# A change to a kernel

A Trainium2 kernel in Tile for eight cores. Each change is traced through the code before it is run; then its result is given, and at the end why.

## The inputs

From the reference program:

~~~python
kernel_name = 'mk_adaln_ffn_d1_seqx_r4_4d2ea3'
~~~

The reference program's inputs, by name, type and shape, before any split over the cores:

~~~text
x: bfloat16 [8, 256, 512]
cond_2048: bfloat16 [8, 512]
L0_cond_W_emb: bfloat16 [512, 1024]
L0_cond_b_emb: bfloat16 [1024]
L0_cond_g_norm: bfloat16 [512]
L0_cond_W_qkv: bfloat16 [512, 1536]
L0_cond_g_q: bfloat16 [32]
L0_cond_g_k: bfloat16 [32]
L0_cond_W_out: bfloat16 [512, 512]
L0_ffn_w1: bfloat16 [1408, 512]
L0_ffn_w2: bfloat16 [512, 1408]
L0_ffn_w3: bfloat16 [1408, 512]
~~~

## The kernel

This version passes the check below. Parts that the changes do not touch are left out, as marked.

~~~python
from contextlib import ExitStack
from concourse import mybir
from concourse.kernels.custom_comms.operand import get_peer_info
from concourse.libnrt import ArmIdentity
BF16 = mybir.dt.bfloat16
F16 = mybir.dt.float16
F32 = mybir.dt.float32
I32 = mybir.dt.int32
ALU = mybir.AluOpType
ACT = mybir.ActivationFunctionType
AX = mybir.AxisListType
ENG = mybir.EngineType
CORES = ("core_a", "core_b", "hbm")
GROUPS = [list(range(8))]
MAGIC = 1536.0
NW = 1408 * 512
SAFE_LOGIT = 70.0
CHUNKS = [(0, 0, 8, 44, 0), (1, 0, 8, 44, 352), (2, 0, 5, 88, 704), (2, 5, 3, 88, 1144)]
PIECES = [(0, slice(0, 256)), (0, slice(256, 512)), (1, slice(0, 256)), (1, slice(256, 512))]
def input_shard_spec():
    return {
        "x": (CORES, None, None),
        "cond_2048": (CORES, None),
        "L0_ffn_w1": (CORES, None),
        "L0_ffn_w2": (CORES, None),
        "L0_ffn_w3": (CORES, None),
    }
def kernel(tc, ins, outs):
# ... lines 29 to 35 left out
    with ExitStack() as stack, tc.sbuf_pool(name="c", bufs=1) as cp, \
# ... lines 37 to 41 left out
        cvec = cp.tile([4, 128], BF16, name="cvec")
        nc.scalar.dma_start(out=cvec[:], in_=cond_d[0].rearrange("(a b) -> a b", b=128))
        x_sb = cp.tile([128, 2, 512], BF16, name="x_sb")
        nc.sync.dma_start(out=x_sb[:], in_=x_d[0].rearrange("(t p) d -> p t d", p=128))
        gvec = cp.tile([12, 128], BF16, name="gvec")
        nc.scalar.dma_start(out=gvec[0:4, :], in_=gn_d[:].rearrange("(a b) -> a b", b=128))
        nc.scalar.dma_start(out=gvec[4:12, :], in_=bemb_d[:].rearrange("(a b) -> a b", b=128))
        wemb = cp.tile([128, 4, 1024], BF16, name="wemb")
# ... lines 50 to 52 left out
        wqkv = cp.tile([128, 4, 1536], BF16, name="wqkv")
        wq_r = wqkv_d[:, :].rearrange("(b p) c -> p b c", p=128)
        def load_qk(h):
            for c in range(2):
                cs = slice(c * 512 + h * 256, c * 512 + h * 256 + 256)
                nc.sync.dma_start(out=wqkv[:, :, cs], in_=wq_r[:, :, cs])
        w13s = cp.tile([88, 2, 2, 512], BF16, name="w13s")
        w2s = cp.tile([64, 1408], BF16, name="w2s")
        load_qk(0)
        nc.sync.dma_start(out=w13s[:, 0], in_=w1_d[:, :].rearrange("(i p) d -> p i d", p=88))
        nc.sync.dma_start(out=w13s[:, 1], in_=w3_d[:, :].rearrange("(i p) d -> p i d", p=88))
        load_qk(1)
        nc.sync.dma_start(out=wqkv[:, :, 1024:1536], in_=wq_r[:, :, 1024:1536])
        w2f = cp.tile([128, 704], BF16, name="w2f")
        wout = cp.tile([128, 4, 512], BF16, name="wout")
        def late_loads():
            nc.gpsimd.dma_start(out=w2f[:], in_=w2_d[:, :].flatten().rearrange("(p f) -> p f", p=128))
            nc.gpsimd.dma_start(out=w2s[:], in_=w2_d[:, :])
            nc.gpsimd.dma_start(out=wout[:], in_=wout_d[:, :].rearrange("(b p) c -> p b c", p=128))
        warm = cp.tile([128, 512], BF16, name="warm")
        nc.vector.memset(warm[:], 0.0)
        onesb = cp.tile([128, 128], BF16, name="onesb")
        nc.vector.memset(onesb[:], 1.0)
        ident = cp.tile([128, 128], BF16, name="ident")
        nc.gpsimd.affine_select(out=ident[:], in_=onesb[:], pattern=[[-1, 128]], compare_op=ALU.is_equal,
                                fill=0.0, base=0, channel_multiplier=1)
        qvec = cp.tile([2, 4, 32], BF16, name="qvec")
        nc.gpsimd.dma_start(out=qvec[0:1], in_=gq_d[None, None, :].broadcast_to([1, 4, 32]))
        nc.gpsimd.dma_start(out=qvec[1:2], in_=gk_d[None, None, :].broadcast_to([1, 4, 32]))
        grow = cp.tile([1, 2, 32], BF16, name="grow")
        nc.gpsimd.dma_start(out=grow[:, 0, :], in_=gq_d[None, :])
        nc.gpsimd.dma_start(out=grow[:, 1, :], in_=gk_d[None, :])
        ones = cp.tile([128, 128], F32, name="ones")
        nc.vector.memset(ones[:], 1.0)
        eps6 = cp.tile([128, 1], F32, name="eps6")
        nc.vector.memset(eps6[:], 1e-6)
        magic = cp.tile([128, 1], F32, name="magic")
        nc.vector.memset(magic[:], MAGIC)
        nmagic = cp.tile([128, 1], F32, name="nmagic")
        nc.vector.memset(nmagic[:], -MAGIC)
        ident16 = cp.tile([128, 128], F16, name="ident16")
        nc.gpsimd.tensor_copy(out=ident16[:], in_=ident[:])
        ind = cp.tile([128, 28], BF16, name="ind")
        nc.vector.memset(ind[:], 0.0)
        e4 = cp.tile([128, 4], BF16, name="e4")
        nc.vector.memset(e4[:], 1.0 / 32)
        e5 = cp.tile([128, 4], BF16, name="e5")
        nc.gpsimd.affine_select(out=e5[:], in_=e4[:], pattern=[[-32, 4]], compare_op=ALU.is_ge,
                                fill=0.0, base=0, channel_multiplier=1)
        nc.gpsimd.affine_select(out=ind[:, 12:16], in_=e5[:], pattern=[[32, 4]], compare_op=ALU.is_ge,
                                fill=0.0, base=31, channel_multiplier=-1)
        ones_big = cp.tile([16, 512], F16, name="ones_big")
        nc.vector.memset(ones_big[:], 1.0)
        bc = cp.tile([16, 4, 4, 32], F16, name="bc")
        nc.gpsimd.affine_select(out=bc[:].rearrange("p a b c -> p (a b) c"),
                                in_=ones_big[:].rearrange("p (a c) -> p a c", c=32),
                                pattern=[[-1, 16], [0, 32]],
                                compare_op=ALU.is_equal, fill=0.0, base=0, channel_multiplier=1)
        sums = cp.tile([128, 3], F32, name="sums")
        nc.vector.memset(sums[:], 0.0)
        v_sb = cp.tile([128, 2, 16, 33], BF16, name="v_sb")
        nc.gpsimd.memset(v_sb[:, :, :, 32:33], 1.0)
        nc.scalar.preload_act_table_set("natural_log_exp_and_others")
        def keep_warm(n, pool=None, tag="s"):
            w_ps = (pool or ps).tile([128, 512], F32, name="w_ps", tag=tag)
            for _ in range(n):
                nc.tensor.matmul(w_ps[:], lhsT=warm[:, 0:128], rhs=warm[:], start=True, stop=True)
        keep_warm(8)
        ssq = cp.tile([128, 2], F32, name="ssq")
        xr = cp.tile([128, 2, 512], BF16, name="xr")
        xrs = cp.tile([128, 2], F32, name="xrs")
        xln = cp.tile([128, 2], F32, name="xln")
        junk = wk.tile([128, 2, 512], BF16, name="junk", tag="junk")
        nc.scalar.activation(out=junk[:, 0, :], in_=x_sb[:, 0, :], func=ACT.Square, accum_out=ssq[:, 0:1])
        nc.vector.scalar_tensor_tensor(out=junk[:, 1, :], in0=x_sb[:, 1, :], scalar=1.0, in1=x_sb[:, 1, :],
                                       op0=ALU.mult, op1=ALU.mult, accum_out=ssq[:, 1:2])
        nc.scalar.activation(out=xln[:], in_=ssq[:], func=ACT.Ln, scale=1.0 / 512, bias=eps6[:])
        nc.scalar.activation(out=xrs[:], in_=xln[:], func=ACT.Exp, scale=-0.5)
        c_ps = pt.tile([128, 4], BF16, name="c_ps", tag="t")
        nc.tensor.transpose(c_ps[:], cvec[:], ident[0:4, 0:4])
        keep_warm(1)
        cond_b = cp.tile([128, 4], BF16, name="cond_b")
        nc.vector.tensor_copy(out=cond_b[:], in_=c_ps[:])
        xT_ps = [pt.tile([128, 4, 128], BF16, name="xT_ps", tag="t") for _ in range(2)]
        xT = cp.tile([128, 4, 256], BF16, name="xT")
        xnT = cp.tile([128, 4, 256], BF16, name="xnT")
        ss_ps = [pq.tile([128, 4], F32, name="ss_ps", tag="q") for _ in range(2)]
        def matvec(i):
            for c in range(4):
                for b in range(4):
                    nc.tensor.matmul(ss_ps[i][:, c:c + 1],
                                     lhsT=wemb[:, b, i * 512 + c * 128:i * 512 + (c + 1) * 128],
                                     rhs=cond_b[:, b:b + 1], start=b == 0, stop=b == 3)
        def xflip(t):
            nc.vector.tensor_scalar(out=xr[:, t, :], in0=x_sb[:, t, :], scalar1=xrs[:, t:t + 1], scalar2=None,
                                    op0=ALU.mult)
            for b in range(4):
                nc.tensor.transpose(xT_ps[t][:, b, :], xr[:, t, b * 128:(b + 1) * 128], ident[:])
            if t == 0:
                nc.scalar.copy(out=xT[:, :, 0:128], in_=xT_ps[0][:])
# ... lines 153 to 159 left out
        g_ps = pt.tile([128, 12], BF16, name="g_ps", tag="t")
        nc.tensor.transpose(g_ps[:], gvec[:], ident[0:12, 0:12])
        gb = cp.tile([128, 12], F32, name="gb")
        nc.vector.tensor_copy(out=gb[:], in_=g_ps[:])
        ss = cp.tile([128, 8], F32, name="ss")
        nc.vector.tensor_tensor(out=ss[:, 0:4], in0=ss_ps[0][:], in1=gb[:, 4:8], op=ALU.add)
        nc.vector.tensor_tensor(out=ss[:, 4:8], in0=ss_ps[1][:], in1=gb[:, 8:12], op=ALU.add)
        a_sc = cp.tile([128, 4], F32, name="a_sc")
        nc.vector.scalar_tensor_tensor(out=a_sc[:], in0=ss[:, 0:4], scalar=1.0, in1=gb[:, 0:4],
                                       op0=ALU.add, op1=ALU.mult)
        q_ps = pt.tile([128, 2], BF16, name="q_ps", tag="t")
        nc.tensor.transpose(q_ps[:], qvec[:].rearrange("p a b -> p (a b)"), ident[0:2, 0:2])
        keep_warm(2)
        for b in range(4):
            nc.vector.tensor_scalar(out=xnT[:, b, :], in0=xT[:, b, :], scalar1=a_sc[:, b:b + 1],
                                    scalar2=ss[:, 4 + b:5 + b], op0=ALU.mult, op1=ALU.add)
        gq_b = cp.tile([128, 2], F32, name="gq_b")
        nc.vector.tensor_copy(out=gq_b[:], in_=q_ps[:])
        gqk = cp.tile([128, 1], F32, name="gqk")
        nc.vector.scalar_tensor_tensor(out=gqk[:], in0=gq_b[:, 0:1], scalar=32 ** -0.5, in1=gq_b[:, 1:2],
                                       op0=ALU.mult, op1=ALU.mult)
        gprod = cp.tile([1, 32], F32, name="gprod")
        gmax = cp.tile([1, 1], F32, name="gmax")
        flag = cp.tile([1, 1], I32, name="flag")
        def flag_of():
            nc.vector.tensor_tensor(out=gprod[:], in0=grow[:, 0, :], in1=grow[:, 1, :], op=ALU.mult)
            nc.vector.tensor_reduce(out=gmax[:], in_=gprod[:], axis=AX.X, op=ALU.max, apply_absolute_value=True)
            nc.vector.tensor_scalar(out=flag[:], in0=gmax[:], scalar1=32 ** 0.5, scalar2=SAFE_LOGIT, op0=ALU.mult,
                                    op1=ALU.is_gt)
        def abs_sum(eng, src, col):
            p, n = src.shape
            if eng is nc.scalar:
                junk2 = wk.tile([128, 1024], BF16, name="junk2", tag="junk2")
                nc.scalar.activation(out=junk2[0:p, 0:n], in_=src, func=ACT.Abs, accum_out=sums[0:p, col:col + 1])
            else:
                eng.tensor_reduce(out=sums[0:p, col:col + 1], in_=src, axis=AX.X, op=ALU.add,
                                  apply_absolute_value=True)
        qk_ps, qk_sb, qkn_sb, rms, rstds, pTs, sq_sb, bc_pss = {}, {}, {}, {}, {}, {}, {}, {}
        o_tok = cp.tile([128, 2, 512], BF16, name="o_tok")
        oT = cp.tile([128, 4, 256], BF16, name="oT")
        def proj(g, h):
            if h == 0:
                if g < 2:
                    qk_ps[g] = pq.tile([128, 512], F32, name="qk_ps", tag="q")[:]
                else:
                    qk_ps[g] = pt.tile([128, 512], F32, name="qk_ps2", tag="t")[:]
            for b in range(4):
                nc.tensor.matmul(qk_ps[g][:, h * 256:(h + 1) * 256],
                                 lhsT=wqkv[:, b, h * 512 + g * 128:h * 512 + (g + 1) * 128],
                                 rhs=xnT[:, b, :], start=b == 0, stop=b == 3)
        def evac(g, eng):
            qk_sb[g] = cp.tile([128, 512], BF16, name=f"qk_sb{g}")
            if eng is nc.scalar:
                nc.scalar.copy(out=qk_sb[g][:], in_=qk_ps[g])
            else:
                nc.vector.tensor_copy(out=qk_sb[g][:], in_=qk_ps[g])
        def squares(g):
            sq_sb[g] = wk.tile([128, 512], BF16, name="sq", tag="sq", bufs=4)
            nc.scalar.activation(out=sq_sb[g][:], in_=qk_ps[g], func=ACT.Square)
        def sumsq(g):
            if g == 0:
                rms[0] = ps.tile([128, 2, 512], F32, name="rms_ps", tag="s")[0:16, 0, 0:256]
            elif g == 2:
                rms[1] = pt.tile([16, 256], F32, name="rms_ps2", tag="t")[:]
            for h in range(2):
                o = 12 - 4 * (2 * h + g % 2)
                nc.tensor.matmul(rms[g // 2], lhsT=ind[:, o:o + 16], rhs=sq_sb[g][:, h * 256:(h + 1) * 256],
                                 start=(g % 2 == 0 and h == 0), stop=(g % 2 == 1 and h == 1))
        def rstd_ln(half):
            rstds["ln", half] = wk.tile([16, 256], F32, name="rln", tag="rln")
            nc.scalar.activation(out=rstds["ln", half][:], in_=rms[half], func=ACT.Ln, bias=eps6[0:16, :])
        def rstd_exp(half):
            rstd = cp.tile([16, 256], F16, name=f"rstd{half}")
            nc.scalar.activation(out=rstd[:], in_=rstds["ln", half][:], func=ACT.Exp, scale=-0.5)
            rstds[half] = rstd
        v_pss = {}
        def vproj(t, bs=(0, 1, 2, 3)):
            if bs[0] == 0:
                v_pss[t] = pt.tile([128, 512], F32, name="v_ps2", tag="t")
            for b in bs:
                nc.tensor.matmul(v_pss[t][:], lhsT=xnT[:, b, t * 128:(t + 1) * 128], rhs=wqkv[:, b, 1024:1536],
                                 start=b == 0, stop=b == 3)
        def vevac(t):
            nc.vector.tensor_copy(out=v_sb[:, t, :, 0:32], in_=v_pss[t][:].rearrange("p (h d) -> p h d", d=32))
        def spread(g):
            bc_ps = pq.tile([128, 512], F32, name="bc_ps", tag="q")
            bc_pss[g] = bc_ps
            for h in range(2):
                nc.tensor.matmul(bc_ps[:, h * 256:(h + 1) * 256],
                                 lhsT=bc[:, 2 * h + g % 2].rearrange("p a b -> p (a b)"), rhs=rstds[g // 2][:],
                                 start=True, stop=True)
        def qknorm(g):
            src, scl = qk_sb[g], bc_pss[g]
            qkn = cp.tile([128, 512], BF16, name=f"qkn{g}")
            qkn_sb[g] = qkn
            nc.vector.scalar_tensor_tensor(out=qkn[:, 0:256], in0=src[:, 0:256], scalar=gqk[:, 0:1],
                                           in1=scl[:, 0:256], op0=ALU.mult, op1=ALU.mult)
            nc.vector.tensor_tensor(out=qkn[:, 256:512], in0=src[:, 256:512], in1=scl[:, 256:512], op=ALU.mult)
        s_pss = {}
        def scores(gs, pr, t):
            s_ps = s_pss[gs, pr, t] = ps.tile([128, 2, 2, 2, 128], F32, name="s_ps", tag="s")
            for n, g in enumerate(gs):
                qkn = qkn_sb[g]
                for kt in range(2):
                    for i in range(2):
                        r = 32 * (2 * pr + i)
                        nc.tensor.matmul(s_ps[:, i, n, kt, :],
                                         lhsT=qkn[r:r + 32, 256 + kt * 128:256 + (kt + 1) * 128],
                                         rhs=qkn[r:r + 32, t * 128:(t + 1) * 128], start=True, stop=True)
        def weigh(gs, pr, t):
            k = len(gs)
            pT = wk.tile([128, 2, k, 2, 128], BF16, name=f"pT{k}", tag=f"pT{k}", bufs=8 if k == 1 else 4)
            nc.scalar.activation(out=pT[:].rearrange("p i a k q -> p i (a k q)"),
                                 in_=s_pss[gs, pr, t][:, :, 0:k].rearrange("p i a k q -> p i (a k q)"), func=ACT.Exp)
            for n, g in enumerate(gs):
                pTs["all", g, pr, t] = pT[:, :, n]
                for i in range(2):
                    for kt in range(2):
                        pTs[g, 2 * pr + i, kt, t] = pT[:, i, n, kt, :]
        o_pss, m_pss = {}, {}
        def pv(t, gs, pool, tag):
            if tag == "s":
                both = pool.tile([128, 2, 512], F32, name="o_ps", tag=tag)
                o_ps = both[:, 0, 0:264].rearrange("p (g j d) -> p g j d", g=2, d=33)
                m_pss[1] = both[:, 1, 0:8].rearrange("p (r f) -> p r f", f=1)
            else:
                o_ps = pool.tile([128, len(gs), 4, 33], F32, name="o_ps", tag=tag)[:]
            o_pss[t, gs] = o_ps
            for k, g in enumerate(gs):
                for j in range(4):
                    for kt in range(2):
                        nc.tensor.matmul(o_ps[:, k, j, 0:33], lhsT=pTs[g, j, kt, t], rhs=v_sb[:, kt, 4 * g + j, :],
                                         start=kt == 0, stop=kt == 1)
        rcs = {}
        def invert(t, gs):
            n = len(gs)
            rcs[t, gs] = wk.tile([128, n, 4, 1], F32, name=f"rc{n}", tag=f"rc{n}")
            nc.vector.reciprocal(out=rcs[t, gs][:], in_=o_pss[t, gs][:, :, :, 32:33])
        def normalise(t, gs):
            o_ps, n = o_pss[t, gs], len(gs)
            if (t, gs) not in rcs:
                invert(t, gs)
            rc = rcs[t, gs]
            nc.vector.tensor_tensor(
                out=o_tok[:, t, gs[0] * 128:(gs[-1] + 1) * 128].rearrange("p (j d) -> p j d", d=32),
                in0=o_ps[:, :, :, 0:32].rearrange("p g j d -> p (g j) d"),
                in1=rc[:].rearrange("p g j o -> p (g j) o").broadcast_to([128, 4 * n, 32]), op=ALU.mult)
        def flip(t, gs, eng=None):
            oT_ps = pt.tile([128, len(gs), 128], BF16, name="oT_ps", tag="t")
            for k, g in enumerate(gs):
                nc.tensor.transpose(oT_ps[:, k, :], o_tok[:, t, g * 128:(g + 1) * 128], ident[:])
            dst = oT[:, gs[0]:gs[-1] + 1, t * 128:(t + 1) * 128]
            if eng is nc.scalar:
                nc.scalar.copy(out=dst, in_=oT_ps[:])
            else:
                nc.vector.tensor_copy(out=dst, in_=oT_ps[:])
        def exp_below_max(t, g, pr, s_ps):
            qkn = qkn_sb[g]
            sv = [x.rearrange("p (k q) -> p k q", k=2) for x in s_ps]
            for kt in range(2):
                for i in range(2):
                    r = 32 * (2 * pr + i)
                    nc.tensor.matmul(sv[i][:, kt, :], lhsT=qkn[r:r + 32, 256 + kt * 128:256 + (kt + 1) * 128],
                                     rhs=qkn[r:r + 32, t * 128:(t + 1) * 128], start=True, stop=True)
            mx = wk.tile([128, 2, 128], BF16, name="mx", tag="mx")
            for i in range(2):
                nc.vector.tensor_reduce(out=mx[:, i], in_=sv[i].rearrange("p k q -> p q k"), axis=AX.X, op=ALU.max)
            mxT = wk.tile([128, 8, 32], BF16, name="mxT", tag="mxT")
            nc.vector.transpose(out=mxT[:].rearrange("p a b -> p (a b)"), in_=mx[:].rearrange("p a b -> p (a b)"))
            m4 = wk.tile([128, 8], BF16, name="m4", tag="m4")
            nc.vector.tensor_reduce(out=m4[:], in_=mxT[:], axis=AX.X, op=ALU.max)
            for h in (64, 32):
                up_half = wk.tile([64, 8], BF16, name="up_half", tag="up_half")
                nc.vector.tensor_copy(out=up_half[0:h, :], in_=m4[h:2 * h, :])
                nc.vector.tensor_tensor(out=m4[0:h, :], in0=m4[0:h, :], in1=up_half[0:h, :], op=ALU.max)
            mrep = wk.tile([128, 8, 32], BF16, name="mrep", tag="mrep")
            for b in range(4):
                nc.vector.tensor_copy(out=mrep[32 * b:32 * b + 32], in_=m4[0:32, :, None].broadcast_to([32, 8, 32]))
            mrow = wk.tile([128, 2, 1, 128], BF16, name="mrow", tag="mrow")
            nc.vector.transpose(out=mrow[:].rearrange("p i o q -> p (i o q)"),
                                in_=mrep[:].rearrange("p a b -> p (a b)"))
            low = wk.tile([128, 2, 2, 128], F32, name="low", tag="low")
            for i in range(2):
                nc.vector.tensor_tensor(out=low[:, i], in0=sv[i], in1=mrow[:, i].broadcast_to([128, 2, 128]),
                                        op=ALU.subtract)
            nc.scalar.activation(out=pTs["all", g, pr, t], in_=low[:], func=ACT.Exp)
        def max_fallback(t):
            with tc.If(unsafe > 0, preferred_fallthrough_block=False):
                s_ps = [(pt if t else pq).tile([128, 256], F32, name="sm_ps", tag="t" if t else "q")[:]
                        for _ in range(2)]
                for g in range(4):
                    for pr in range(2):
                        exp_below_max(t, g, pr, s_ps)
        pay13 = [cp.tile([128, 2, 2, 4, 44], BF16, name="pay130"), cp.tile([128, 2, 4, 88], BF16, name="pay131")]
        pay2 = cp.tile([128, 11, 64], BF16, name="pay2")
        wall13 = [cp.tile([128, 8, 2, 4, n], BF16, name=f"wall13{i}") for i, n in enumerate((44, 44, 88))]
        wall2 = cp.tile([128, 8, 11, 64], BF16, name="wall2")
        mean = cp.tile([128, 4], F32, name="mean")
        nmean = cp.tile([128, 4], F32, name="nmean")
        rmean = cp.tile([128, 4], F32, name="rmean")
        every = [cp.tile([128, 8, n], F32, name=f"every{n}") for n in (2, 1)]
        wqs = {}
        def send_sums(i):
            src = sums[:, 0:2] if i == 0 else sums[:, 2:3]
            inc = cc.remote_dma_broadcast_einops(every[i][:], src, remote_sem=cc.sems[4 + i],
                                                 repeat="R p f -> S p R f")
            cc.wait_inc(cc.sems[4 + i], inc, acquire=[every[i][:]])
        def means_sum(i):
            if i == 0:
                m_pss[i] = pt.tile([128, 8, 2], F32, name="m_ps", tag="t")[:]
            nc.tensor.matmul(m_pss[i], lhsT=ones[:], rhs=every[i][:], start=True, stop=True)
        def means(i):
            cs = slice(0, 2) if i == 0 else slice(2, 3)
            if i == 0:
                means_sum(i)
            m_ps = m_pss[i]
            nc.vector.tensor_reduce(out=mean[:, cs], in_=m_ps.rearrange("p r f -> p f r"), axis=AX.X, op=ALU.add)
            nc.vector.tensor_scalar(out=mean[:, cs], in0=mean[:, cs], scalar1=1.0 / NW, scalar2=1e-5, op0=ALU.mult,
                                    op1=ALU.max)
            nc.vector.tensor_scalar(out=nmean[:, cs], in0=mean[:, cs], scalar1=-1.0, scalar2=None, op0=ALU.mult)
            nc.vector.reciprocal(out=rmean[:, cs], in_=mean[:, cs])
        wcls = {}
        def wclip13(i, w):
            if w == 0:
                wcls[i] = wk.tile([88, 2, 512], BF16, name="wcl", tag="wcl")
                wqs[i] = wk.tile([88, 2, 512], F16, name="wq", tag="wq")
            nc.vector.tensor_scalar(out=wcls[i][:, w], in0=w13s[:, w, i], scalar1=mean[0:88, w:w + 1],
                                    scalar2=nmean[0:88, w:w + 1], op0=ALU.min, op1=ALU.max)
        def wround13(i, w, eng):
            eng.tensor_scalar(out=wqs[i][:, w], in0=wcls[i][:, w], scalar1=rmean[0:88, w:w + 1],
                              scalar2=MAGIC, op0=ALU.mult, op1=ALU.add)
        wt_pss = {}
        def wflip13(i):
            wt_ps = wt_pss[i] = pt.tile([128, 2, 4, 88], F16, name="wt_ps", tag="t")
            for w in range(2):
                for b in range(4):
                    nc.tensor.transpose(wt_ps[:, w, b, :], wqs[i][:, w, b * 128:(b + 1) * 128], ident16[0:88, 0:88])
        def wevac13(i, eng):
            wt_ps = wt_pss[i]
            if i == 0:
                dst = pay13[0][:].rearrange("p q w b c -> p q (w b) c")
                src = wt_ps[:].rearrange("p w b (q c) -> p q (w b) c", q=2)
            else:
                dst, src = (z[:].rearrange("p w b c -> p (w b c)") for z in (pay13[1], wt_ps))
            if eng is nc.scalar:
                nc.scalar.activation(out=dst, in_=src, func=ACT.Identity, bias=nmagic[:])
            else:
                nc.vector.tensor_scalar(out=dst, in0=src, scalar1=MAGIC, scalar2=None, op0=ALU.subtract)
        def wquant2():
            wcl2 = cp.tile([64, 1408], BF16, name="wcl2")
            wq2 = cp.tile([64, 2, 8, 88], F16, name="wq2")
            nc.vector.tensor_scalar(out=wcl2[:], in0=w2s[:], scalar1=mean[0:64, 2:3], scalar2=nmean[0:64, 2:3],
                                    op0=ALU.min, op1=ALU.max)
            cl = wcl2[:].rearrange("p (r i c) -> p i r c", i=2, c=88)
            for dst, src in ((wq2[:, 0].rearrange("p r (a c) -> p (r a c)", c=44).rearrange(
                    "p (q r c) -> p q r c", q=2, c=44), cl[:, 0].rearrange("p r (q c) -> p q r c", c=44)),
                    (wq2[:, 1], cl[:, 1])):
                nc.gpsimd.tensor_scalar(out=dst, in0=src, scalar1=rmean[0:64, 2:3], scalar2=MAGIC, op0=ALU.mult,
                                        op1=ALU.add)
            wqs[2] = wq2
        def wflip2():
            wt_ps = pt.tile([128, 11, 64], F16, name="wt2_ps", tag="t")
            src = wqs[2][:].rearrange("p i r c -> p (i r c)")
            for j in range(11):
                nc.tensor.transpose(wt_ps[:, j, :], src[:, j * 128:(j + 1) * 128], ident16[0:64, 0:64])
            nc.scalar.activation(out=pay2[:].rearrange("p j c -> p (j c)"), in_=wt_ps[:].rearrange("p j c -> p (j c)"),
                                 func=ACT.Identity, bias=nmagic[:])
        walls = (*wall13, wall2)
        def send_weight(*ks):
            for k in ks:
                src = (pay13[0][:, 0], pay13[0][:, 1], pay13[1][:], pay2[:])[k]
                dst = walls[k]
                pat = "p r j c -> p r (j c)" if k == 3 else "p r w b c -> p r (w b c)"
                inc = cc.remote_dma_broadcast_einops(dst[:].rearrange(pat), src.rearrange(pat.replace(" r", "")),
                                                     remote_sem=cc.sems[k], repeat="R p f -> S p R f")
                cc.wait_inc(cc.sems[k], inc, acquire=[dst[:]])
        fins = [cp.tile([128, cs.stop - cs.start], BF16, name=f"fin{k}") for k, (_, cs) in enumerate(PIECES)]
        st = [dict(), dict()]
        def outproj(t, i, gs):
            tk = slice(t * 128, (t + 1) * 128)
            if gs[0] == 0:
                if t == 0 and i:
                    y_ps = ps.tile([128, 2, 512], F32, name="y_ps", tag="s")[:, 0, 0:256]
                else:
                    y_ps = pq.tile([128, 256], F32, name="y_ps", tag="q")[:]
                st[t]["y", i] = y_ps
            y_ps = st[t]["y", i]
            for g in gs:
                own = g // 2 == i
                res = y_ps[:, (g % 2) * 128:(g % 2 + 1) * 128]
                if own and g == 3:
                    nc.tensor.matmul(res, lhsT=oT[:, g, tk], rhs=ident[:], start=False, stop=False,
                                     skip_group_check=True)
                nc.tensor.matmul(y_ps, lhsT=oT[:, g, tk], rhs=wout[:, g, i * 256:(i + 1) * 256], start=g == 0,
                                 stop=g == 3)
                if own and g < 3:
                    nc.tensor.matmul(res, lhsT=oT[:, g, tk], rhs=ident[:], start=False, stop=False,
                                     skip_group_check=True)
        def yquant(t):
            y_ps = [st[t]["y", i] for i in range(2)]
            am = wk.tile([128, 2], F32, name="am", tag="am")
            nc.vector.tensor_reduce(out=am[:, 0:1], in_=y_ps[0], axis=AX.X, op=ALU.max, apply_absolute_value=True)
            top = wk.tile([128, 1], F32, name="top", tag="top")
            nc.vector.tensor_scalar(out=top[:], in0=am[:, 0:1], scalar1=1e-5, scalar2=None, op0=ALU.max)
            nc.vector.tensor_reduce(out=am[:, 1:2], in_=y_ps[1], axis=AX.X, op=ALU.max, apply_absolute_value=True)
            dq = wk.tile([128, 1], F32, name="dq", tag="dq")
            nc.vector.tensor_scalar(out=dq[:], in0=am[:, 1:2], scalar1=top[:], scalar2=1.0 / 127, op0=ALU.max,
                                    op1=ALU.mult)
            sc = wk.tile([128, 1], F32, name="sc", tag="sc")
            nc.vector.reciprocal(out=sc[:], in_=dq[:])
            yq = [wk.tile([128, 256], F16, name=f"yq{i}", tag=f"yq{i}") for i in range(2)]
# ... lines 471 to 473 left out
            c13 = wk.tile([128, 2], F32, name="c13", tag="c13")
            nc.vector.tensor_scalar(out=c13[:], in0=mean[:, 0:2], scalar1=dq[:], scalar2=None, op0=ALU.mult)
            st[t].update(c13=c13, yq=yq)
        def floor_of(t):
            c13 = st[t]["c13"]
            floor = wk.tile([128, 2], F32, name="floor", tag="floor")
            nc.vector.reciprocal(out=floor[:, 0:1], in_=c13[:, 1:2])
            nc.vector.tensor_scalar(out=floor[:, 1:2], in0=floor[:, 0:1], scalar1=1e-5 / 127, scalar2=None,
                                    op0=ALU.mult)
            st[t].update(floor=floor)
        def yflip(t):
            yq = st[t]["yq"]
            xq = [wk.tile([128, 2, 128], BF16, name=f"xq{i}", tag=f"xq{i}") for i in range(2)]
            yT_ps = pt.tile([128, 4, 128], F16, name="yT_ps", tag="t")
            for b in range(4):
                nc.tensor.transpose(yT_ps[:, b, :], yq[b // 2][:, (b % 2) * 128:(b % 2 + 1) * 128], ident16[:])
            st[t]["yT"] = yT_ps
            st[t]["xq"] = xq
        def yevac(t):
            xq = st[t]["xq"]
            for i in range(2):
                nc.vector.tensor_scalar(out=xq[i][:], in0=st[t]["yT"][:, 2 * i:2 * i + 2, :], scalar1=MAGIC,
                                        scalar2=127.0, op0=ALU.subtract, op1=ALU.min)
            hh = wk.tile([128, 1409], F32, name="hh", tag="hh")
            hm = wk.tile([128, 4], F32, name="hm", tag="hm")
            st[t].update(hh=hh, hm=hm)
        def up(t, c):
            s = st[t]
            xq = s["xq"]
            k, r0, nr, width, _ = CHUNKS[c]
            h_ps = ps.tile([128, 2, 512], F32, name="h_ps", tag="s")
            for w in range(2):
                for b in range(4):
                    nc.tensor.matmul(h_ps[:, w, 0:nr * width].rearrange("p (r c) -> p r c", r=nr), lhsT=xq[b // 2][:, b % 2, :],
                                     rhs=wall13[k][:, r0:r0 + nr, w, b, :], start=b == 0, stop=b == 3)
            s["h", c] = h_ps
        def up_post(t, c):
            s = st[t]
            c13, hh, hm, h_ps = s["c13"], s["hh"], s["hm"], s["h", c]
            _, _, nr, width, lo = CHUNKS[c]
            n = nr * width
            sg = wk.tile([128, 440], F32, name="sg", tag="sg")
            nc.scalar.activation(out=sg[:, 0:n], in_=h_ps[:, 0, 0:n], func=ACT.Silu, scale=c13[:, 0:1])
            nc.vector.tensor_tensor(out=hh[:, lo:lo + n], in0=h_ps[:, 1, 0:n], in1=sg[:, 0:n], op=ALU.mult)
        def up_max(t, c):
            hh, hm = st[t]["hh"], st[t]["hm"]
            _, _, nr, width, lo = CHUNKS[c]
            n = nr * width
            last = c == 3
            nc.vector.tensor_reduce(out=hm[:, c:c + 1], in_=hh[:, lo:lo + n + last], axis=AX.X, op=ALU.max,
                                    apply_absolute_value=True)
            if c == 2:
                nc.vector.tensor_reduce(out=hh[:, 1408:1409], in_=hm[:, 0:3], axis=AX.X, op=ALU.max)
        def hscale(t):
            s = st[t]
            hd = wk.tile([128, 1], F32, name="hd", tag="hd")
            nc.vector.tensor_scalar(out=hd[:], in0=s["hm"][:, 3:4], scalar1=1.0 / 127, scalar2=s["floor"][:, 1:2],
                                    op0=ALU.mult, op1=ALU.max)
            hf = wk.tile([128, 1], F32, name="hf", tag="hf")
            nc.vector.reciprocal(out=hf[:], in_=hd[:])
            hq = wk.tile([128, 1408], F16, name="hq", tag="hq")
            hT = wk.tile([128, 11, 128], BF16, name="hT", tag="hT")
            s.update(hd=hd, hf=hf, hq=hq, hT=hT)
        def hround(t, eng, lo, hi):
            hq, hh, hf = st[t]["hq"], st[t]["hh"], st[t]["hf"]
            if eng is nc.scalar:
                nc.scalar.activation(out=hq[:, lo:hi], in_=hh[:, lo:hi], func=ACT.Identity, scale=hf[:],
                                     bias=magic[:])
            else:
                nc.vector.tensor_scalar(out=hq[:, lo:hi], in0=hh[:, lo:hi], scalar1=hf[:], scalar2=MAGIC,
                                        op0=ALU.mult, op1=ALU.add)
        def outscale(t):
            ho = wk.tile([128, 1], F32, name="ho", tag="ho")
            nc.vector.tensor_scalar(out=ho[:], in0=st[t]["hd"][:], scalar1=st[t]["c13"][:, 1:2],
                                    scalar2=mean[:, 2:3], op0=ALU.mult, op1=ALU.mult)
            st[t]["ho"] = ho
        def hflip(t, lo, hi, pool=None, tag="t"):
            hq, hT = st[t]["hq"], st[t]["hT"]
            hT_ps = (pool or pt).tile([128, 4, 128], F16, name="hT_ps", tag=tag)
            for j in range(lo, hi):
                nc.tensor.transpose(hT_ps[:, j - lo, :], hq[:, j * 128:(j + 1) * 128], ident16[:])
            nc.vector.tensor_scalar(out=hT[:, lo:hi, :], in0=hT_ps[:, 0:hi - lo, :], scalar1=MAGIC,
                                    scalar2=127.0, op0=ALU.subtract, op1=ALU.min)
        def down(t, lo, hi, cs=slice(0, 512)):
            if lo == 0:
                st[t]["o2", cs.start] = pq.tile([128, 512], F32, name="o2_ps", tag="q")
            rs = slice(cs.start // 64, cs.stop // 64)
            for j in range(lo, hi):
                nc.tensor.matmul(st[t]["o2", cs.start][:, cs].rearrange("p (r c) -> p r c", c=64),
                                 lhsT=st[t]["hT"][:, j, :], rhs=wall2[:, rs, j, :], start=j == 0, stop=j == 10)
        def finish(k, off_dve=False):
            t, cs = PIECES[k]
            if off_dve:
                od = wk.tile([128, 256], F32, name="od", tag="od")
                nc.scalar.activation(out=od[:], in_=st[t]["o2", cs.start][:, cs], func=ACT.Identity,
                                     scale=st[t]["ho"][:])
                nc.gpsimd.tensor_tensor(out=fins[k][:], in0=od[:], in1=x_sb[:, t, cs], op=ALU.add)
                return
            nc.vector.scalar_tensor_tensor(out=fins[k][:], in0=st[t]["o2", cs.start][:, cs], scalar=st[t]["ho"][:],
                                           in1=x_sb[:, t, cs], op0=ALU.mult, op1=ALU.add)
        cc = stack.enter_context(tc.collective(
            replica_groups=GROUPS, shared_outs=[w[:] for w in (*walls, *every)], sems=6))
        proj(0, 0)
        proj(0, 1)
        flag_of()
        abs_sum(nc.scalar, w13s[:, 0].rearrange("p i d -> p (i d)"), 0)
        abs_sum(nc.vector, w13s[:, 1].rearrange("p i d -> p (i d)"), 1)
        send_sums(0)
        late_loads()
        squares(0)
        proj(1, 0)
        proj(1, 1)
        evac(0, nc.vector)
        sumsq(0)
        squares(1)
        evac(1, nc.vector)
        proj(2, 0)
        sumsq(1)
        rstd_ln(0)
        rstd_exp(0)
        proj(2, 1)
        squares(2)
        evac(2, nc.vector)
        proj(3, 0)
        spread(0)
        spread(1)
        proj(3, 1)
        squares(3)
        qknorm(0)
        qknorm(1)
        sumsq(2)
        scores((0,), 0, 0)
        scores((0,), 1, 0)
        weigh((0,), 0, 0)
        sumsq(3)
        rstd_ln(1)
        weigh((0,), 1, 0)
        rstd_exp(1)
        evac(3, nc.vector)
        scores((1,), 0, 0)
        weigh((1,), 0, 0)
        scores((1,), 1, 0)
        weigh((1,), 1, 0)
        vproj(0, (0, 1))
        spread(2)
        spread(3)
        abs_sum(nc.vector, w2f[:], 2)
        send_sums(1)
        qknorm(2)
        qknorm(3)
        vproj(0, (2, 3))
        scores((0, 1), 0, 1)
        weigh((0, 1), 0, 1)
        vproj(1, (0, 1))
        for g in (2, 3):
            for pr in range(2):
                scores((g,), pr, 0)
                weigh((g,), pr, 0)
            if g == 2:
                vproj(1, (2, 3))
        vevac(0)
        vevac(1)
        means(0)
        for w in range(2):
            wclip13(0, w)
            wround13(0, w, nc.vector)
        scores((0, 1), 1, 1)
        unsafe = nc.values_load_multi_w_load_instructions(
            flag[0:1, 0:1], engines=[ENG.PE, ENG.Activation, ENG.DVE], min_val=0, max_val=1)[1][0]
        max_fallback(0)
        weigh((0, 1), 1, 1)
        pv(0, (0, 1), pt, "t")
        pv(0, (2, 3), pq, "q")
        wflip13(0)
        wevac13(0, nc.scalar)
        send_weight(0, 1)
        scores((2, 3), 0, 1)
        weigh((2, 3), 0, 1)
        invert(0, (0, 1))
        normalise(0, (0, 1))
        normalise(0, (2, 3))
        wclip13(1, 0)
        wround13(1, 0, nc.gpsimd)
        flip(0, (0, 1))
        wclip13(1, 1)
        wround13(1, 1, nc.gpsimd)
        flip(0, (2, 3))
        outproj(0, 0, (0, 1))
        outproj(0, 1, (0, 1))
        scores((2, 3), 1, 1)
        weigh((2, 3), 1, 1)
        outproj(0, 0, (2, 3))
        outproj(0, 1, (2, 3))
        max_fallback(1)
        wflip13(1)
        pv(1, (0, 1), pq, "q")
        pv(1, (2, 3), ps, "s")
        yquant(0)
        wevac13(1, nc.scalar)
        send_weight(2)
        yflip(0)
        means_sum(1)
# ... lines 676 to 679 left out
        normalise(1, (2, 3))
        means(1)
        nc.scalar.preload_act_table_set("silu_and_others")
        up(0, 0)
# ... lines 684 to 741 left out
        gats = [cp.tile([128, 8, cs.stop - cs.start], BF16, name=f"gat{k}") for k, (_, cs) in enumerate(PIECES)]
# ... lines 743 to 762 left out
~~~

## The check

Each version is built for the chip and then run in the instruction-level simulator with its race detector on. The run must end, and the outputs must be finite and agree with the reference within bounds. A version can fail by a data race, a semaphore race, a deadlock, NaN or inf, wrong values, a read of memory that it has not written, or a refusal by the build. The simulator fills memory that was never written with NaN and refuses most reads of bytes that still belong to an earlier tile. Tile gives a tile its slot at its first write; tiles of one tag take their slots in the order in which the code first writes them, while other ready work may be reordered; a deadlock over slots is found when the kernel is built.

## Change 1, to the kernel above

~~~diff
--- before.py
+++ after.py
@@ -94,12 +94,20 @@
         nc.gpsimd.tensor_copy(out=ident16[:], in_=ident[:])
         ind = cp.tile([128, 28], BF16, name="ind")
         nc.vector.memset(ind[:], 0.0)
+        e128 = cp.tile([128, 4, 32], BF16, name="e128")
+        nc.vector.memset(e128[:], 1.0 / 32)
         e4 = cp.tile([128, 4], BF16, name="e4")
         nc.vector.memset(e4[:], 1.0 / 32)
         e5 = cp.tile([128, 4], BF16, name="e5")
         nc.gpsimd.affine_select(out=e5[:], in_=e4[:], pattern=[[-32, 4]], compare_op=ALU.is_ge,
                                 fill=0.0, base=0, channel_multiplier=1)
         nc.gpsimd.affine_select(out=ind[:, 12:16], in_=e5[:], pattern=[[32, 4]], compare_op=ALU.is_ge,
+                                fill=0.0, base=31, channel_multiplier=-1)
+        e6 = cp.tile([128, 4, 32], BF16, name="e6")
+        nc.gpsimd.affine_select(out=e6[:], in_=e128[:], pattern=[[-32, 4], [0, 32]], compare_op=ALU.is_ge,
+                                fill=0.0, base=0, channel_multiplier=1)
+        blk = cp.tile([128, 4, 32], BF16, name="blk")
+        nc.gpsimd.affine_select(out=blk[:], in_=e6[:], pattern=[[32, 4], [0, 32]], compare_op=ALU.is_ge,
                                 fill=0.0, base=31, channel_multiplier=-1)
         ones_big = cp.tile([16, 512], F16, name="ones_big")
         nc.vector.memset(ones_big[:], 1.0)
@@ -192,8 +200,8 @@
                 junk2 = wk.tile([128, 1024], BF16, name="junk2", tag="junk2")
                 nc.scalar.activation(out=junk2[0:p, 0:n], in_=src, func=ACT.Abs, accum_out=sums[0:p, col:col + 1])
             else:
-                eng.tensor_reduce(out=sums[0:p, col:col + 1], in_=src, axis=AX.X, op=ALU.add,
-                                  apply_absolute_value=True)
+                nc.vector.tensor_reduce(out=sums[0:p, col:col + 1], in_=src, axis=AX.X, op=ALU.add,
+                                        apply_absolute_value=True)
         qk_ps, qk_sb, qkn_sb, rms, rstds, pTs, sq_sb, bc_pss = {}, {}, {}, {}, {}, {}, {}, {}
         o_tok = cp.tile([128, 2, 512], BF16, name="o_tok")
         oT = cp.tile([128, 4, 256], BF16, name="oT")
@@ -213,21 +221,33 @@
                 nc.scalar.copy(out=qk_sb[g][:], in_=qk_ps[g])
             else:
                 nc.vector.tensor_copy(out=qk_sb[g][:], in_=qk_ps[g])
-        def squares(g):
+        def squares(g, eng):
+            sq_sb[g] = wk.tile([128, 512], BF16, name="sq", tag="sq", bufs=4)
+            eng.tensor_tensor(out=sq_sb[g][:], in0=qk_sb[g][:], in1=qk_sb[g][:], op=ALU.mult)
+        def direct_squares(g):
             sq_sb[g] = wk.tile([128, 512], BF16, name="sq", tag="sq", bufs=4)
             nc.scalar.activation(out=sq_sb[g][:], in_=qk_ps[g], func=ACT.Square)
+        def direct_ln(g):
+            if g == 0:
+                rstds["ms"] = ps.tile([128, 2, 512], F32, name="ms_ps", tag="s")
+            ms_ps = rstds["ms"][:, g, :]
+            nc.tensor.matmul(ms_ps, lhsT=blk[:].rearrange("p a b -> p (a b)"), rhs=sq_sb[g][:], start=True,
+                             stop=True)
+            rstds["ln", g] = wk.tile([128, 512], F32, name="dln", tag="dln")
+            nc.scalar.activation(out=rstds["ln", g][:], in_=ms_ps, func=ACT.Ln, bias=eps6[:])
+        def direct_exp(g):
+            rstds["d", g] = wk.tile([128, 512], F32, name="drs", tag="drs")
+            nc.scalar.activation(out=rstds["d", g][:], in_=rstds["ln", g][:], func=ACT.Exp, scale=-0.5)
         def sumsq(g):
-            if g == 0:
-                rms[0] = ps.tile([128, 2, 512], F32, name="rms_ps", tag="s")[0:16, 0, 0:256]
-            elif g == 2:
-                rms[1] = pt.tile([16, 256], F32, name="rms_ps2", tag="t")[:]
+            if g == 2:
+                rms[1] = pt.tile([16, 256], F32, name="rms_ps", tag="t")
             for h in range(2):
                 o = 12 - 4 * (2 * h + g % 2)
-                nc.tensor.matmul(rms[g // 2], lhsT=ind[:, o:o + 16], rhs=sq_sb[g][:, h * 256:(h + 1) * 256],
-                                 start=(g % 2 == 0 and h == 0), stop=(g % 2 == 1 and h == 1))
+                nc.tensor.matmul(rms[1][:], lhsT=ind[:, o:o + 16], rhs=sq_sb[g][:, h * 256:(h + 1) * 256],
+                                 start=(g == 2 and h == 0), stop=(g == 3 and h == 1))
         def rstd_ln(half):
             rstds["ln", half] = wk.tile([16, 256], F32, name="rln", tag="rln")
-            nc.scalar.activation(out=rstds["ln", half][:], in_=rms[half], func=ACT.Ln, bias=eps6[0:16, :])
+            nc.scalar.activation(out=rstds["ln", half][:], in_=rms[half][:], func=ACT.Ln, bias=eps6[0:16, :])
         def rstd_exp(half):
             rstd = cp.tile([16, 256], F16, name=f"rstd{half}")
             nc.scalar.activation(out=rstd[:], in_=rstds["ln", half][:], func=ACT.Exp, scale=-0.5)
@@ -235,21 +255,21 @@
         v_pss = {}
         def vproj(t, bs=(0, 1, 2, 3)):
             if bs[0] == 0:
-                v_pss[t] = pt.tile([128, 512], F32, name="v_ps2", tag="t")
+                v_pss[t] = (pt if t else pq).tile([128, 512], F32, name="v_ps2", tag="t" if t else "q")
             for b in bs:
                 nc.tensor.matmul(v_pss[t][:], lhsT=xnT[:, b, t * 128:(t + 1) * 128], rhs=wqkv[:, b, 1024:1536],
                                  start=b == 0, stop=b == 3)
         def vevac(t):
             nc.vector.tensor_copy(out=v_sb[:, t, :, 0:32], in_=v_pss[t][:].rearrange("p (h d) -> p h d", d=32))
         def spread(g):
-            bc_ps = pq.tile([128, 512], F32, name="bc_ps", tag="q")
+            bc_ps = (pq if g == 2 else pt).tile([128, 512], F32, name="bc_ps", tag="q" if g == 2 else "t")
             bc_pss[g] = bc_ps
             for h in range(2):
                 nc.tensor.matmul(bc_ps[:, h * 256:(h + 1) * 256],
                                  lhsT=bc[:, 2 * h + g % 2].rearrange("p a b -> p (a b)"), rhs=rstds[g // 2][:],
                                  start=True, stop=True)
         def qknorm(g):
-            src, scl = qk_sb[g], bc_pss[g]
+            src, scl = (qk_ps[g], rstds["d", g]) if g < 2 else (qk_sb[g], bc_pss[g])
             qkn = cp.tile([128, 512], BF16, name=f"qkn{g}")
             qkn_sb[g] = qkn
             nc.vector.scalar_tensor_tensor(out=qkn[:, 0:256], in0=src[:, 0:256], scalar=gqk[:, 0:1],
@@ -268,7 +288,7 @@
                                          rhs=qkn[r:r + 32, t * 128:(t + 1) * 128], start=True, stop=True)
         def weigh(gs, pr, t):
             k = len(gs)
-            pT = wk.tile([128, 2, k, 2, 128], BF16, name=f"pT{k}", tag=f"pT{k}", bufs=8 if k == 1 else 4)
+            pT = wk.tile([128, 2, k, 2, 128], BF16, name=f"pT{k}", tag=f"pT{k}", bufs=12 if k == 1 else 2)
             nc.scalar.activation(out=pT[:].rearrange("p i a k q -> p i (a k q)"),
                                  in_=s_pss[gs, pr, t][:, :, 0:k].rearrange("p i a k q -> p i (a k q)"), func=ACT.Exp)
             for n, g in enumerate(gs):
@@ -390,7 +410,7 @@
                               scalar2=MAGIC, op0=ALU.mult, op1=ALU.add)
         wt_pss = {}
         def wflip13(i):
-            wt_ps = wt_pss[i] = pt.tile([128, 2, 4, 88], F16, name="wt_ps", tag="t")
+            wt_ps = wt_pss[i] = (pt if i else pq).tile([128, 2, 4, 88], F16, name="wt_ps", tag="t" if i else "q")
             for w in range(2):
                 for b in range(4):
                     nc.tensor.transpose(wt_ps[:, w, b, :], wqs[i][:, w, b * 128:(b + 1) * 128], ident16[0:88, 0:88])
@@ -573,82 +593,77 @@
                                            in1=x_sb[:, t, cs], op0=ALU.mult, op1=ALU.add)
         cc = stack.enter_context(tc.collective(
             replica_groups=GROUPS, shared_outs=[w[:] for w in (*walls, *every)], sems=6))
+        def attend(gs, pr, t):
+            scores(gs, pr, t)
+            weigh(gs, pr, t)
+        abs_sum(nc.scalar, w13s[:, 0].rearrange("p i d -> p (i d)"), 0)
         proj(0, 0)
         proj(0, 1)
+        direct_squares(0)
+        proj(1, 0)
+        direct_ln(0)
+        proj(1, 1)
+        abs_sum(nc.vector, w13s[:, 1].rearrange("p i d -> p (i d)"), 1)
         flag_of()
-        abs_sum(nc.scalar, w13s[:, 0].rearrange("p i d -> p (i d)"), 0)
-        abs_sum(nc.vector, w13s[:, 1].rearrange("p i d -> p (i d)"), 1)
         send_sums(0)
         late_loads()
-        squares(0)
-        proj(1, 0)
-        proj(1, 1)
-        evac(0, nc.vector)
-        sumsq(0)
-        squares(1)
-        evac(1, nc.vector)
+        direct_exp(0)
+        direct_squares(1)
         proj(2, 0)
-        sumsq(1)
-        rstd_ln(0)
-        rstd_exp(0)
         proj(2, 1)
-        squares(2)
+        direct_ln(1)
+        direct_exp(1)
+        qknorm(0)
         evac(2, nc.vector)
+        squares(2, nc.vector)
         proj(3, 0)
-        spread(0)
-        spread(1)
         proj(3, 1)
-        squares(3)
-        qknorm(0)
+        attend((0,), 0, 0)
+        attend((0,), 1, 0)
+        evac(3, nc.vector)
+        squares(3, nc.vector)
         qknorm(1)
+        vproj(0, (0, 1))
         sumsq(2)
-        scores((0,), 0, 0)
-        scores((0,), 1, 0)
-        weigh((0,), 0, 0)
+        attend((0,), 0, 1)
+        attend((0,), 1, 1)
         sumsq(3)
         rstd_ln(1)
-        weigh((0,), 1, 0)
         rstd_exp(1)
-        evac(3, nc.vector)
-        scores((1,), 0, 0)
-        weigh((1,), 0, 0)
-        scores((1,), 1, 0)
-        weigh((1,), 1, 0)
-        vproj(0, (0, 1))
+        vproj(0, (2, 3))
+        attend((1,), 0, 0)
+        attend((1,), 1, 0)
+        means(0)
         spread(2)
         spread(3)
-        abs_sum(nc.vector, w2f[:], 2)
-        send_sums(1)
+        wclip13(0, 0)
+        wround13(0, 0, nc.gpsimd)
+        wclip13(0, 1)
+        wround13(0, 1, nc.gpsimd)
+        vproj(1, (0, 1))
+        attend((1,), 0, 1)
         qknorm(2)
+        vproj(1, (2, 3))
+        attend((2,), 0, 0)
+        attend((2,), 1, 0)
         qknorm(3)
-        vproj(0, (2, 3))
-        scores((0, 1), 0, 1)
-        weigh((0, 1), 0, 1)
-        vproj(1, (0, 1))
-        for g in (2, 3):
-            for pr in range(2):
-                scores((g,), pr, 0)
-                weigh((g,), pr, 0)
-            if g == 2:
-                vproj(1, (2, 3))
+        wflip13(0)
+        attend((3,), 0, 0)
+        attend((3,), 1, 0)
         vevac(0)
         vevac(1)
-        means(0)
-        for w in range(2):
-            wclip13(0, w)
-            wround13(0, w, nc.vector)
-        scores((0, 1), 1, 1)
+        scores((1,), 1, 1)
         unsafe = nc.values_load_multi_w_load_instructions(
             flag[0:1, 0:1], engines=[ENG.PE, ENG.Activation, ENG.DVE], min_val=0, max_val=1)[1][0]
         max_fallback(0)
-        weigh((0, 1), 1, 1)
+        wevac13(0, nc.scalar)
+        send_weight(0, 1)
+        weigh((1,), 1, 1)
         pv(0, (0, 1), pt, "t")
         pv(0, (2, 3), pq, "q")
-        wflip13(0)
-        wevac13(0, nc.scalar)
-        send_weight(0, 1)
-        scores((2, 3), 0, 1)
-        weigh((2, 3), 0, 1)
+        attend((2, 3), 0, 1)
+        abs_sum(nc.vector, w2f[:], 2)
+        send_sums(1)
         invert(0, (0, 1))
         normalise(0, (0, 1))
         normalise(0, (2, 3))
@@ -660,8 +675,7 @@
         flip(0, (2, 3))
         outproj(0, 0, (0, 1))
         outproj(0, 1, (0, 1))
-        scores((2, 3), 1, 1)
-        weigh((2, 3), 1, 1)
+        attend((2, 3), 1, 1)
         outproj(0, 0, (2, 3))
         outproj(0, 1, (2, 3))
         max_fallback(1)
~~~

### Trace

1. The hunks, in order.
 - Setup: new `e128`, `e6`, `blk` (bf16 [128,4,32], 256 B per partition each).
 - `abs_sum`: the non-scalar branch now names `nc.vector`.
 - `squares` now multiplies `qk_sb[g]`. New `direct_squares`, `direct_ln` (PSUM tag "s", wk tag "dln") and `direct_exp` (wk tag "drs").
 - `sumsq` and `rstd_ln` serve only the second half, through `rms[1]` in tag "t".
 - `vproj(0)` moves to "q"; `spread(3)` moves to "t"; `qknorm` takes `qk_ps` and `drs` for g<2.
 - `pT1` goes to 12 slots and `pT2` to 2. `wflip13(0)` moves to "q".
 - The main sequence is reordered; `send_sums(1)` now follows `send_weight(0, 1)`.

2. Is `blk` block-diagonal? `e6` keeps p − 32a ≥ 0 and `blk` keeps 31 − p + 32a ≥ 0, so column (a, c) is 1/32 exactly for p in 32a..32a+31. For p=0 only a=0 survives; for p=70 only a=2; for p=127 only a=3. `affine_select` reads `e128`, which the memset fills. The old tail `fill=0.0, base=31` still closes the `ind` select. The mask is right.

3. Direct path, g=0. `proj(0, 0)` and `proj(0, 1)` fill `qk_ps[0]`, and `direct_squares(0)` writes `sq`. The matmul with `blk` gives each partition the mean square of its 32 rows into `ms[:, 0, :]`, 512 fp32, one bank. Ln with `bias=eps6[:]`, then Exp at −0.5, gives the rstd on all 128 partitions. For g=1 the same goes to bank 1 of the same tile, whose `start=True` clears bits only in its own bank. The key `rstds["ms"]` is set at g=0 before g=1 reads it. Values agree with the old sumsq/spread route.

4. `qknorm` for g<2: `in0` is PSUM `qk_ps[g]`, `in1` is SBUF `drs`. The Trainium skill's PSUM page allows at most one PSUM tensor input to a VectorE instruction; there is one. For g≥2 the PSUM input is `bc_pss[g]` alone. `qk_sb[0]` and `qk_sb[1]` no longer exist, and no printed line reads them.

5. Second half. `sumsq(2)` starts at g=2, h=0 and stops at g=3, h=1. The offsets 12−4·(2h+g%2) are 12, 4, 8, 0, each with 16 columns, inside `ind`'s 28. `squares(2, nc.vector)` and `squares(3, nc.vector)` follow their `evac`. `rms[1]` is now a tile, and both uses add `[:]`. `spread` reads `rstds[1]`, written by `rstd_exp(1)`. Names and order hold.

6. pT counts. Single calls: four for g=0, four for g=1 including the late `weigh((1,), 1, 1)`, two each for g=2 and g=3 at t=0: 12, matching `bufs=12`. Pairs: two for (2,3) at t=1, matching 2. Bytes: 12·1024 + 2·2048 = 16384, against 8·1024 + 4·2048 = 16384 before. Every `pTs[g, j, kt, t]` that `pv` reads has a writer, and each fallback comes after all weighs for its t.

7. wk tags "dln" and "drs", 2048 B per slot. With even one slot, `direct_exp(1)` would wait for `qknorm(0)`, which needs only `qk_ps[0]`, `drs` 0 and `gqk`: no cycle. The pool declarations are left out, so a space total cannot be formed; the three bf16 masks add 768 B, while `qk_sb0`, `qk_sb1` and `rstd0` leave.

8. PSUM slots. If "s" has two slots of two banks, four banks remain; two live `ss_ps` tiles in "q" and two live `xT_ps` tiles in "t" suggest 2 and 2, though the lines that say so are left out. Tag "s": `ms_ps` is freed by `direct_ln(1)` before the first scores; then scores and weigh alternate. Fine.

9. Tag "t": qk2, qk3, rms, m_ps, bc3, v1. rms follows `evac(2)`; m_ps follows `evac(3)`; bc3 takes rms's slot after `rstd_ln(1)`; v1 takes m_ps's slot after the reduce in `means(0)`. `pv(0, (0, 1))` follows `qknorm(3)` and `vevac(1)`. No cycle.

10. Tag "q": qk0, qk1, v0, bc2, wt0, then two `sm_ps` in `max_fallback(0)`, then pv. v0 follows `qknorm(0)`; bc2 follows `qknorm(1)`; wt0 follows `qknorm(2)`. The first `sm_ps` takes v0's slot after `vevac(0)`. The second needs wt0's slot, which only `wevac13(0, nc.scalar)` frees, and that line stands after the `tc.If`. Can this close a cycle? `wevac13(0)` reads `wt_ps` and `nmagic` and writes `pay13[0]`; nothing in the conditional block feeds it. Ready work may be reordered, so it can be placed ahead of the block, after which both slots are free. A cycle would need the block to be begun without its slots while later work is barred; instructions cannot interleave inside the block, but the printed lines do not force it to begin early. The place stays open as the riskiest one.

11. Quantisation and sends. `means(0)` comes after `send_sums(0)`, whose columns 0 and 1 are written earlier by both `abs_sum` calls. `wround13(0, w, nc.gpsimd)` touches only SBUF `wcl`, `rmean` and `wq`, so GpSimd's ban on PSUM is kept. `wflip13(0)` follows both rounds, and `send_weight(0, 1)` follows the evacuation.

12. `send_sums(1)` later: `sums[:, 2:3]` is written by the `abs_sum` just before it, on `cc.sems[5]`, while weights 0 and 1 use sems 0 and 1. No two waits share a semaphore, and `means_sum(1)` still follows. `w2f` comes from `late_loads()` earlier.

13. Precision: squares of bf16-rounded q and k for groups 2 and 3 differ by bf16 rounding; for groups 0 and 1 the rstd is now fp32 rather than fp16. Small against a bounded comparison.

14. Weighing: arithmetic, names, slot counts and operand rules close. The one serious risk is step 10, where the conditional block needs both "q" slots while one is held by `wt_ps`; the independence of `wevac13(0, nc.scalar)` from the block lets it run first. The forecast is a pass, with a slot deadlock at build as the main alternative.

Verdict before the run: it passes the check (chance of passing: 60 in 100).

### Result

The version deadlocked.

~~~text
concourse.bass_interp.DeadlockException: Deadlock detected!
Tile sm_ps_526 (needed by I-525, BassTileConditionalBlock from kernel.py::367) is waiting for a slot of tag 'q' of pool 'pq' (bufs=2); only 1 of that tag's slots is held (by wt_ps_483), but this control-flow block can't start until as many are free as its body uses.
If the tiles on a line above must be live at the same time, raise bufs= for their tag or give some of them another tag.
Core 0, ins I-752, InstActivation from kernel.py::425 deadlocked waiting for instruction I-525, BassTileConditionalBlock from kernel.py::367 to start in instruction I-752
Core 0, ins I-753, InstRemoteDMABroadcastHostgenTriggerAnt from kernel.py::453 deadlocked waiting for instruction I-752, InstActivation from kernel.py::425 to complete in instruction I-753
Core 0, ins I-754, InstRemoteWaitInc from kernel.py::455 deadlocked waiting for instruction I-753, InstRemoteDMABroadcastHostgenTriggerAnt from kernel.py::453 to complete in instruction I-754
Core 0, ins I-755, InstRemoteDMABroadcastHostgenTriggerAnt from kernel.py::453 deadlocked waiting for instruction I-752, InstActivation from kernel.py::425 to complete in instruction I-755
Core 0, ins I-755, InstRemoteDMABroadcastHostgenTriggerAnt from kernel.py::453 deadlocked waiting for instruction I-754, InstRemoteWaitInc from kernel.py::455 to start in instruction I-755
Core 0, ins I-756, InstRemoteWaitInc from kernel.py::455 deadlocked waiting for instruction I-755, InstRemoteDMABroadcastHostgenTriggerAnt from kernel.py::453 to complete in instruction I-756
Core 0, ins I-758, InstActivation from kernel.py::292 deadlocked waiting for instruction I-752, InstActivation from kernel.py::425 to start in instruction I-758
Core 0, ins I-760, InstMatmult from kernel.py::311 deadlocked waiting for instruction I-555, InstActivation from kernel.py::365 to complete in instruction I-760
[cut]
~~~

## Trying a fix

Step 10 named the place: `sm_ps_526` in I-525 lacks the slot that `wt_ps_483` holds. The text (cut) shows I-752, `wevac13(0, nc.scalar)`, waiting for I-525: Activation keeps it behind the block, so it is not reordered. The evacuation must precede `max_fallback(0)`; its inputs are ready there and tag 'q' stays unchanged.

~~~diff
--- before.py
+++ after.py
@@ -656,6 +656,6 @@
         unsafe = nc.values_load_multi_w_load_instructions(
             flag[0:1, 0:1], engines=[ENG.PE, ENG.Activation, ENG.DVE], min_val=0, max_val=1)[1][0]
+        wevac13(0, nc.scalar)
         max_fallback(0)
-        wevac13(0, nc.scalar)
         send_weight(0, 1)
         weigh((1,), 1, 1)
~~~

With the evacuation first, `wt_ps` gives up its slot before the block starts, and `vevac(0)` has freed the other, so both `sm_ps` tiles fit. The evacuation needs only `wflip13(0)` and `nmagic`, so no new cycle arises. `max_fallback(1)` needs both 't' slots, whose users are evacuated before it. What remains is a fault that the build deadlock hid: a race around the later `send_sums(1)`, or rounding. These seem small risks. Chance of passing: 85 in 100.

The patched version passed the check.

The run confirms that with `wevac13(0, nc.scalar)` ahead of `max_fallback(0)` the build, the race detector and the bounds are satisfied; the patched version was not run on a chip. The patch cures the fault and keeps the whole change. It gives up no start that the change could have had, since the block could not start while `wt_ps` held its slot. Moving `wflip13(0)` behind the block as well would, by the same rule, keep `wt_ps` out of the block's way; that was not run.

## Why change 1 failed

The deciding rule stands in the message: a control-flow block starts only when as many slots are free as its body uses, here two with `bufs=2`. Under `tc.manual_schedule`, as here, a later instruction on a listed engine that the block uses stays behind it, whatever its data. Before the change `wflip13(0)` stood after `max_fallback(0)` and wrote to tag "t", so no `wt_ps` held a "q" slot there.

On a chip. The build stops while the instructions are being ordered, so no program exists and nothing reaches a chip.

The trace in hindsight. Step 10 found the right place and then closed it wrongly. From "nothing in the conditional block feeds it" it concluded that the evacuation can be placed ahead of the block. Under `tc.manual_schedule`, data independence does not let an instruction on a listed engine pass a control-flow block written earlier that uses that engine.

The printed code shows that this block is Activation work: `exp_below_max` has an `nc.scalar.activation`, and `unsafe` is loaded for `ENG.Activation`. Step 10 was also wrong that a cycle would need the block "to be begun without its slots": the block only waited for them, and the evacuation was held back until it started. That the block was not forced "to begin early" therefore missed the point.

The step's list of "q" tiles, qk0, qk1, v0, bc2, wt0, was correct. Step 14 inherited the error. The patched version passed with the same tags and slot counts, so only the place of the evacuation had to change.

To carry over. When a tile is moved to a tag that an `If` body also uses, check every holder beyond the slots that the body leaves over. A last reader written after the block on one of the block's engines cannot be counted on to run first.
